# A change to a kernel

A Trainium2 kernel in raw Bass. Each change is traced through the code before it is run; then its result is given, and at the end why.

## The inputs

The reference program's inputs, by name, type and shape:

~~~text
x: float32 [8, 256, 512]
ctx_2048: float32 [8, 256, 512]
mask_BxSxS2_ff0: float32 [8, 256, 256]
g_xattn: float32 [1]
g_ffn: float32 [1]
L0_xattn_wq: float32 [512, 512]
L0_xattn_bq: float32 [512]
L0_xattn_wk: float32 [512, 512]
L0_xattn_bk: float32 [512]
L0_xattn_wv: float32 [512, 512]
L0_xattn_bv: float32 [512]
L0_xattn_wo: float32 [512, 512]
L0_xattn_bo: float32 [512]
L0_ffn_w_gate: float32 [1408, 512]
L0_ffn_w_up: float32 [1408, 512]
L0_ffn_w_down: float32 [512, 1408]
L0_ffn_up_reorder_index: int32 [512]
L0_ffn_down_reorder_index: int32 [1408]
~~~

## The kernel

This version passes the check below. Parts that the changes do not touch are left out, as marked.

~~~python
from contextlib import ExitStack
import concourse.bass as bass
from concourse import mybir
F32 = mybir.dt.float32
BF16 = mybir.dt.bfloat16
FP16 = mybir.dt.float16
ALU = mybir.AluOpType
ACT = mybir.ActivationFunctionType
AX = mybir.AxisListType
P = 128
ROUND = 1.5 * 2.0**23
TWO20 = 2.0**20
# ... lines 13 to 16 left out
LEAD = 12
def need(eng, sem, count):
    if isinstance(count, int) and count <= 0:
        return
    eng.wait_ge(sem, count)
def need_alone(eng, passed, *waits):
    counts = [n if isinstance(n, int) else eng.to_reg(n) for _, n in waits]
    eng.wait_ge(*passed)
    for (sem, _), n in zip(waits, counts):
        need(eng, sem, n)
def build(nc, x, ctx_in, mask, g_xattn, g_ffn, wq, bq, wk, bk, wv, bv, wo, bo,
          w_gate, w_up, w_down, up_index, down_index, out):
    NB, N, C = x.shape
    L = ctx_in.shape[1]
    I = w_gate.shape[0]
    H = 16
    Dh = C // H
    NT = N // P
    CC = C // P
    IC = I // P
    LC = L // P
    HG = H // 4
    ISD = float(Dh) ** -0.5
    assert (NT, CC, LC, Dh, HG, SLOTS) == (2, 4, 2, 32, 4, H) and N == L == 256 and IC * P == I
    CHUNKS = [(0, 512), (512, 512), (1024, I - 1024)]
    NCH = len(CHUNKS)
# ... lines 43 to 49 stand in the diff
            return stack.enter_context(nc.sbuf_tensor(name, shape, dt))
        def sem(name):
            return stack.enter_context(nc.semaphore(name))
        wqT = sb("wqT", [P, CC, C], BF16)
        woT = sb("woT", [P, CC, C], BF16)
# ... lines 55 to 64 left out
        wd_scale = sb("wd_scale", [P, C])
        bq_col = sb("bq_col", [P, CC])
        bk_col = sb("bk_col", [P, CC])
# ... lines 68 to 70 left out
        w8_s = sb("w8_s", [P, 2, CC])
# ... lines 72 to 82 left out
        x_in = sb("x_in", [P, NT, C])
        c_in = sb("c_in", [P, NT, C])
        mask_sb = sb("mask_sb", [P, 2, NT, L])
# ... lines 86 to 97 stand in the diff
        ve = sb("ve", [P, NT])
        rstd = sb("rstd", [P, NT])
        xs = sb("xs", [P, 6, NT])
        prob = sb("prob", [P, 2, NT, L])
# ... lines 102 to 108 left out
        x2 = sb("x2", [P, NT, C])
# ... lines 110 to 118 left out
        ts_ = sb("ts", [P, 5, NT])
        mag = sb("mag", [P, 2, 512])
        q8 = sb("q8", [P, NT * I], BF16)
        centred = q8[:, 0:2 * NT * C].bitcast(F32).rearrange("p (t c) -> p t c", t=NT)
        neg_mean = xs[:, 5, :]
# ... lines 124 to 130 stand in the diff
                for n in ("s0", "s1", "t0", "t1", "o", "a", "g", "u")]
        S_BANK, T_BANK, O_BANK, A_BANK, G_BANK, U_BANK = bank[0:2], bank[2:4], bank[4], bank[5], bank[6], bank[7]
# ... lines 133 to 144 stand in the diff
        u_scaled gu_ready t_ready t_scaled tT_ps tT_out_dve tT_out_act d_ps y2_ready out_ready stored""".split()
        s = {n: sem(n) for n in names}
        block = stack.enter_context(nc.Block())
        def ctxT(c):
            return c_in[:, c % 2, (c // 2) * L:(c // 2 + 1) * L]
        def k_bank(W, hf):
            return A_BANK if hf == 0 else O_BANK if W else G_BANK
# ... lines 152 to 154 left out
        def pieces(name, act=None):
            return [e for e in range(len(PRO)) if PRO[e][0] == name and (act is None or by_act(e) == act)]
        PRO_ACT = sum(by_act(e) for e in range(len(PRO)))
        PRO_DVE = len(PRO) - PRO_ACT
# ... lines 159 to 167 stand in the diff
            return isinstance(b, int) and b == 0
        def unit_of(w):
            if w < IC:
                return wgT, wg_scale, w, C, w
# ... lines 172 to 185 left out
        def _(sp):
            def load8(name, w):
                sp.dma_start(raw8[name], w.rearrange("(c p) i -> p c i", p=P)).then_inc(s[f"w{name}_loaded"], 16)
            load8("q", wq)
            load8("k", wk)
            def step(b, par, A):
# ... lines 192 to 195 left out
                sp.dma_start(x_in[:, :, :], x[bass.ds(b, 1)].rearrange("o (t p) c -> p (o t) c", p=P)).then_inc(s["x_loaded"], 16)
                if not first_step(b):
                    need_alone(sp, (s["wq_loaded"], 16), (s["v_ps"], 2 * b))
                sp.dma_start(c_in[:, :, :], ctx_in[bass.ds(b, 1)].rearrange("o (t p) c -> p (o t) c", p=P)).then_inc(s["ctx_loaded"], 16)
                if first_step(b):
                    load8("v", wv)
# ... lines 202 to 219 stand in the diff
                step(b, b % 2, True)
            sp.wait_ge(s["stored"], 16 * NB)
        @block.gpsimd
        def _(pool):
            for name in ("out_ready",):
# ... lines 225 to 235 left out
            def load_unit(w):
                if w < 2 * IC:
# ... lines 238 to 240 left out
                    pool.indirect_dma_start(unit_raw(w), None, src, bass.IndirectOffsetOnAxis(ap=index[:, c:c + 1], axis=0)).then_inc(s[f"wf_loaded_{w % 4}"], 16)
# ... lines 242 to 247 left out
            def step(b, par, A, OLD, D, W):
                B2 = b - 2
                for slot in range(SLOTS):
# ... lines 251 to 266 left out
                    if A and slot == 0:
                        need_alone(pool, (s["pow_const"], 1), (s["x_moments"], b + 1))
                        pool.tensor_scalar(ve[:, :], mv[:, :, 1], EPS_LN, None, ALU.add).then_inc(s["x_var"], 1)
                        pool.wait_ge(s["x_var"], 2 * b + 1)
                        pool.tensor_tensor(rstd[:, :], ve[:, :], neg_half[:, :], ALU.pow).then_inc(s["x_var"], 1)
                    if D and OLD and slot == 1:
                        for t in range(NT):
                            pool.wait_ge(s["y_scaled"], 2 * B2 + t + 1)
                            pool.tensor_tensor(x2[:, t, :], rows[:, t, :], x_plus[:, par, t, :], ALU.add).then_inc(s["x2_ready"], 1)
                    if D and slot == 2:
                        need_alone(pool, (s["pow_const"], 1), (s["x2_moments"], b - 1))
                        pool.tensor_scalar(ve2[:, :], mv2[:, :, 1], EPS_LN, None, ALU.add).then_inc(s["x2_var"], 1)
                        pool.wait_ge(s["x2_var"], 2 * B2 + 1)
                        pool.tensor_tensor(rstd2[:, :], ve2[:, :], neg_half[:, :], ALU.pow).then_inc(s["x2_var"], 1)
                    if A and slot == 4:
                        if first_step(b):
                            pool.wait_ge(s["bias_ready"], 2)
                        pool.wait_ge(s["x_loaded"], 16 * (b + 1))
# ... lines 285 to 288 left out
                    if D and 6 <= slot < 6 + NT * NCH:
# ... lines 290 to 292 left out
                        if OLD:
                            pool.tensor_tensor(up[:, c % 2, 0:w], up[:, c % 2, 0:w], wu_scale[:, off:off + w], ALU.mult).then_inc(s["u_scaled"], 1)
                            pool.wait_ge(s["u_scaled"], 6 * B2 + c + 1)
                        pool.wait_ge(s["g_ready"], 1 + 6 * B2 + c + 1)
                        pool.tensor_tensor(up[:, c % 2, 0:w], gate[:, c % 2, 0:w], up[:, c % 2, 0:w], ALU.mult).then_inc(s["gu_ready"], 1)
# ... lines 298 to 304 stand in the diff
                    pool.wait_ge(s["stored"], 16 * (b - 1))
            step(0, 0, True, False, False, True)
            step(1, 1, True, True, False, True)
            for b in range(2, NB):
# ... lines 309 to 312 left out
        def _(act):
# ... lines 314 to 316 left out
            act.dma_start(bq_col[:, :], bq.rearrange("(c p) -> p c", p=P), allow_slow_non_contiguous=True).then_inc(s["small_loaded"], 16)
            act.dma_start(bk_col[:, :], bk.rearrange("(c p) -> p c", p=P), allow_slow_non_contiguous=True).then_inc(s["small_loaded"], 16)
            for n, g in enumerate((g_xattn, g_ffn)):
                act.dma_start(gates[:, n:n + 1], g.rearrange("(a n) -> a n", a=1).to_broadcast([P, 1])).then_inc(s["small_loaded"], 16)
            act.dma_start(bo_row[:, :], bo.rearrange("(a n) -> a n", a=1).to_broadcast([P, C])).then_inc(s["row_loaded"], 16)
            act.dma_start(bv_row[:, :], bv.rearrange("(a n) -> a n", a=1).to_broadcast([P, C])).then_inc(s["row_loaded"], 16)
            def pro_evac(name):
                for e in pieces(name, True):
                    o = PRO[e][1]
                    act.wait_ge(s["pro_turned"], e + 1)
# ... lines 327 to 335 left out
            act.wait_ge(s["small_loaded"], 64)
            act.activation(tgate[:, :], gates[:, :], ACT.Tanh).then_inc(s["tanh_ready"], 1)
            def step(b, par, A, NEW, OLD, D, W):
                B2 = b - 2
                def at_most(v, cap):
                    return min(v, cap) if isinstance(v, int) else v
                def mag_t(t, chunks):
                    act.wait_ge(s["t_scaled"], 8 * B2 + 4 * t + 4)
                    for k in chunks:
# ... lines 345 to 347 left out
                        act.activation(mag[:, J % 2, 0:w], t_sb[:, t, off:off + w], ACT.Abs, scale=ts_[:, 4, t:t + 1])
                        act.activation(t_sb[:, t, off:off + w], t_sb[:, t, off:off + w], ACT.Copy,
                                       scale=ts_[:, 3, t:t + 1]).then_inc(s["mag_ready"], 1)
                def mag_x2(t):
                    act.wait_ge(s["x2_scaled"], 5 * B2 + 5)
# ... lines 353 to 365 stand in the diff
                                   ACT.Copy).then_inc(s["ctxT_ready"], 1)
                for slot in range(SLOTS):
                    if first_step(b) and slot == 2:
                        pro_evac("v")
                    if first_step(b) and slot == 3:
                        round8("o", 1)
                    if first_step(b) and slot == 6:
                        act.wait_ge(s["wo_bc"], 1)
                        act.activation(wo_scale[:, :], O_BANK[:, :], ACT.Copy, scale=tgate[:, 0:1]).then_inc(s["wo_scale_ready"], 1)
                    if D and slot == 0:
                        act.wait_ge(s["oqT_ps"], b - 1)
# ... lines 377 to 383 stand in the diff
                        act.activation(turned[:, 2 * N:4 * N], A_BANK[:, :], ACT.Identity, bias=-ROUND).then_inc(s["xT_out_act"], 1)
                    if D and slot in (12, 14):
                        t = (slot - 12) // 2
                        act.wait_ge(s["tT_ps"], 1 + 2 * B2 + t + 1)
                        if t == 0:
                            act.wait_ge(s["q_ps"], at_most(2 * (b + 1), 2 * NB))
# ... lines 390 to 404 left out
                    if NEW if slot >= LEAD else OLD:
                        h = slot - LEAD if slot >= LEAD else slot + 4
                        hb = par if slot >= LEAD else 1 - par
                        act.wait_ge(s["masked"], n + 1)
# ... lines 409 to 415 left out
                    if NEW if slot > LEAD else OLD:
                        act.wait_ge(s["turned_ps"], n)
                        if isinstance(b, int) and n == 1:
                            act.wait_ge(s["pro_turned"], 4)
# ... lines 420 to 422 left out
                    if OLD and slot % 4 == 1:
# ... lines 424 to 426 left out
                        act.activation(oT[:, g, :], O_BANK[:, 0:N], ACT.Copy).then_inc(s["oT_ready"], 1)
                    if A and slot in (0, 1):
                        ctxT_out(slot)
                    if OLD and slot == 15:
                        act.wait_ge(s["o_scaled"], 4 * b)
                        for t in range(NT):
                            ins = act.activation(rows[:, t, :], rows[:, t, :], ACT.Identity, bias=ROUND,
# ... lines 434 to 440 stand in the diff
                            act.wait_ge(s["tT_ps"], 1 + 2 * B2)
                        for t in range(NT):
                            ins = act.activation(centred[:, t, :], x_in[:, t, :], ACT.Identity, bias=neg_mean[:, t:t + 1])
# ... lines 444 to 451 left out
                        mag_x2(0)
                        mag_x2(1)
# ... lines 454 to 464 stand in the diff
                        act.wait_ge(s["g_ready"], 1 + 6 * B2 + c + 1)
                        act.wait_ge(s["t_ready"], 1 + 6 * B2 + c)
                        act.activation(th[:, 0:w], gate[:, c % 2, 0:w], ACT.Tanh, scale=0.5).then_inc(s["tanh_done"], 1)
                    for u in W and wf_steps(b, slot) or []:
# ... lines 469 to 494 left out
        def _(pe):
# ... lines 496 to 498 left out
            def pro_turn(name):
                for e in pieces(name):
# ... lines 501 to 508 left out
                    else:
                        pe.wait_ge(s["w8_ints"], 1 if name == "q" else 2)
                        for o in range(2):
                            for c in range(CC):
                                ins = pe.transpose(half(pro_bank(e))[:, (o * CC + c) * P:(o * CC + c + 1) * P],
                                                   ints8[:, (2 * piece + o) * C + c * P:(2 * piece + o) * C + (c + 1) * P], ident_h[:, :])
                    ins.then_inc(s["pro_turned"], 1)
            pro_turn("k")
# ... lines 517 to 531 stand in the diff
                    else:
                        pe.wait_ge(s["q_scaled"], 2 * b + 1)
# ... lines 534 to 537 left out
                    ins.then_inc(s["q_ps"], 1)
                for slot in range(SLOTS):
                    n = 16 * b + slot - LEAD
                    hp = slot % 2
                    if first_step(b) and slot == 1:
                        pro_turn("v")
                    if first_step(b) and slot == 4:
# ... lines 545 to 551 stand in the diff
                        ins.then_inc(s["wo_bc"], 1)
                    if first_step(b) and slot == 6:
# ... lines 554 to 561 stand in the diff
                        for lc in range(LC):
                            for t in range(NT):
                                ins = pe.transpose(T_BANK[1 - hp][:, lc * N + t * P:lc * N + (t + 1) * P],
# ... lines 565 to 575 left out
                    if A and slot in (0, 1):
                        if slot == 0:
                            pe.wait_ge(s["ctx_loaded"], 16 * (b + 1))
                            need(pe, s["o_normed"], 2 * (b - 1))
                        else:
                            pe.wait_ge(s["ctxT_ready"], 2 * b + 1)
# ... lines 582 to 585 left out
                        ins.then_inc(s["ctxT_ps"], 1)
                    if OLD and slot % 4 == 1:
                        g = slot // 4
                        pe.wait_ge(s["turned_out"], 16 * (b - 1) + 4 * g + 4)
                        if g == 0:
# ... lines 591 to 597 stand in the diff
                            pe.wait_ge(s["sx_ready"], b + 1)
                        for lc in range(LC):
                            for j in range(4):
                                ins = pe.matmul(O_BANK[32 * j:32 * j + 32, 0:N],
# ... lines 602 to 612 left out
                    if OLD and slot == 14:
                        pe.wait_ge(s["oT_ready"], 4 * b)
                        if A:
                            pe.wait_ge(s["v_ready"], 2 * b + 2)
# ... lines 617 to 626 left out
                    if A and slot == 6:
# ... lines 628 to 630 left out
                        for t in range(NT):
                            ins = pe.matmul(O_BANK[:, N + t * P:N + (t + 1) * P], ones[:, :], diag[:, t, :], start=True, stop=True,
                                            skip_group_check=True)
# ... lines 634 to 647 left out
                    if A and slot in (2, 3):
                        hf = slot - 2
                        if hf == 0:
                            pe.wait_ge(s["ctxT_ready"], 2 * b + 2)
# ... lines 652 to 659 left out
                        ins.then_inc(s["k_ps"], 1)
                    if A and slot in (10, 11):
                        lt = slot - 10
                        if lt == 0:
                            pe.wait_ge(s["q_scaled"], 2 * b + 2)
# ... lines 665 to 669 left out
                        ins.then_inc(s["v_ps"], 1)
                    if A and slot in (4, 5):
# ... lines 672 to 678 stand in the diff
                            for t in range(NT):
                                ins = pe.transpose(A_BANK[:, c * N + t * P:c * N + (t + 1) * P],
                                                   centred[:, t, (2 * hf + c) * P:(2 * hf + c + 1) * P], ident[:, :])
                        ins.then_inc(s["xT_ps"], 1)
# ... lines 683 to 691 stand in the diff
                        for t, bk_ in enumerate((U_BANK, G_BANK)):
                            for c in range(CC):
# ... lines 694 to 696 left out
                    if D and 5 <= slot < 5 + NT * NCH:
                        c6 = slot - 5
                        t, (off, w) = c6 // NCH, CHUNKS[c6 % NCH]
# ... lines 700 to 706 stand in the diff
                                ins = pe.matmul(bk_[:, 0:w], x2T[:, c, t * P:(t + 1) * P], wT[:, c, off:off + w], start=(c == 0),
                                                stop=(c == CC - 1))
                            ins.then_inc(s[done], 1)
                    if A and slot == 7:
# ... lines 711 to 739 left out
        def _(dve):
# ... lines 741 to 754 left out
                dve.tensor_scalar(ints8, raw8[name].rearrange("p c i -> p (c i)"), ROUND, None, ALU.subtract).then_inc(s["w8_ints"], 1)
# ... lines 756 to 771 left out
            dve.wait_ge(s["small_loaded"], 64)
            dve.tensor_scalar(bq_col[:, :], bq_col[:, :], ISD, None, ALU.mult).then_inc(s["bias_ready"], 1)
            dve.wait_ge(s["row_loaded"], 32)
            dve.wait_ge(s["tanh_ready"], 1)
            dve.tensor_scalar(bo_row[:, :], bo_row[:, :], tgate[:, 0:1], None, ALU.mult).then_inc(s["bias_ready"], 1)
            pro_evac("q")
            def to_fp8(*jobs):
                for J, m, v, dst, w in jobs:
                    dve.wait_ge(s["mag_ready"], J + 1)
                    dve.scalar_tensor_tensor(v, m[:, 0:w], M_LEAST, v, ALU.max, ALU.add).then_inc(s["sum_ready"], 1)
                for J, m, v, dst, w in jobs:
# ... lines 783 to 787 left out
                    dve.scalar_tensor_tensor(dst, m[:, 0:w], M_LEAST, v, ALU.max, ALU.subtract).then_inc(s["q8_ready"], 1)
            def step(b, par, A, NEW, OLD, D, W):
                B2 = b - 2
                def at_most(v, cap):
                    return min(v, cap) if isinstance(v, int) else v
                def q_scale(hf):
                    dve.wait_ge(s["q_ps"], 2 * b + hf + 1)
                    if hf == 0:
# ... lines 796 to 817 stand in the diff
                        need(dve, s["pv_done"], 4 * (b - 1))
                    dve.tensor_tensor(v_sb[:, par, lt, :], V_BANK[lt][:, :], bv_row[:, :], ALU.add).then_inc(s["v_ready"], 1)
                def t_chunk(c):
# ... lines 821 to 825 left out
                    dve.scalar_tensor_tensor(t_sb[:, t, off:off + w], th[:, 0:w], 1.0, up[:, c % 2, 0:w], ALU.add,
                                             ALU.mult).then_inc(s["t_ready"], 1)
                def t_to_fp8(t, chunks):
                    if t == 0 and 0 in chunks:
                        dve.wait_ge(s["xT_ps"], at_most(2 * (b + 1), 2 * NB))
                        dve.wait_ge(s["tT_ps"], 1 + 2 * B2)
# ... lines 832 to 844 stand in the diff
                    if first_step(b) and slot == 2:
                        pro_evac("v")
# ... lines 847 to 854 left out
                    if A and slot == 0:
                        dve.wait_ge(s["x_loaded"], 16 * (b + 1))
# ... lines 857 to 864 left out
                        dve.tensor_scalar(neg_mean[:, :], mv[:, :, 0], -1.0, None, ALU.mult).then_inc(s["x_neg_mean"], 1)
                    if D and slot == 0:
                        dve.wait_ge(s["oqT_ps"], b - 1)
                        dve.wait_ge(s["d_ps"], 1 + 2 * B2)
                        dve.tensor_scalar(turned[:, 0:2 * N], G_BANK[:, :], ROUND, None, ALU.subtract).then_inc(s["oq_out_dve"], 1)
                    n = 16 * b + slot - LEAD
# ... lines 871 to 877 stand in the diff
                                                           -1.0, 3.4e38, ALU.add, ALU.min, neg_max[:, hp, t:t + 1])
                        ins.then_inc(s["masked"], 1)
                    if A and slot == 5:
                        dve.wait_ge(s["xT_ps"], 2 * b + 1)
                        need(dve, s["y_ps"], 2 * (b - 1))
                        dve.tensor_scalar(turned[:, 0:2 * N], A_BANK[:, :], ROUND, None, ALU.subtract).then_inc(s["xT_out_dve"], 1)
# ... lines 884 to 887 left out
                    if A and slot == 7:
                        dve.wait_ge(s["sx_ps"], b + 1)
                        dve.tensor_copy(sx_row[:, :], O_BANK[:, N:2 * N]).then_inc(s["sx_ready"], 1)
                    if D and slot in (12, 14):
                        t = (slot - 12) // 2
                        dve.wait_ge(s["tT_ps"], 1 + 2 * B2 + t + 1)
                        if t == 0:
                            dve.wait_ge(s["q_ps"], at_most(2 * (b + 1), 2 * NB))
                        else:
                            dve.wait_ge(s["d_ps"], 1 + 2 * B2 + 1)
                        dve.tensor_copy(turned[:, 0:8 * P], half(G_BANK)).then_inc(s["tT_out_dve"], 1)
                    if A and slot in (11, 12):
                        v_out(slot - 11)
                    if OLD and slot in (14, 15):
                        t = slot - 14
                        if t == 0:
                            dve.wait_ge(s["exped"], 16 * b)
                            dve.reciprocal(rinv[:, :], row_sum[:, 1 - par, :]).then_inc(s["sums_inv"], 1)
# ... lines 906 to 917 left out
                    if D and 6 <= slot < 6 + NT * NCH:
# ... lines 919 to 922 left out
                        dve.scalar_tensor_tensor(gate[:, c % 2, 0:w], G_BANK[:, 0:w], x2s[:, 5, t:t + 1], wg_scale[:, off:off + w],
                                                 ALU.mult, ALU.mult).then_inc(s["g_ready"], 1)
                        if not OLD:
                            dve.wait_ge(s["u_ps"], 1 + 6 * B2 + c + 1)
                            dve.scalar_tensor_tensor(up[:, c % 2, 0:w], U_BANK[:, 0:w], x2s[:, 5, t:t + 1], wu_scale[:, off:off + w],
                                                     ALU.mult, ALU.mult).then_inc(s["u_ready"], 1)
                    for u in W and wf_steps(b, slot) or []:
                        if u < W_UNITS:
# ... lines 931 to 936 left out
                            dve.tensor_scalar(wf_s[:, p4:p4 + 1], wf_max[:, p4:p4 + 1], 1.0 / 448.0, None, ALU.mult).then_inc(s["wf_scaled"], 1)
                            dve.wait_ge(s["wf_scaled"], k0 + 2)
                            dve.reciprocal(wf_r[:, p4:p4 + 1], wf_s[:, p4:p4 + 1]).then_inc(s["wf_scaled"], 1)
                            dve.tensor_scalar(diag_w[:, p4, :], ident[:, :], wf_s[:, p4:p4 + 1], None, ALU.mult).then_inc(s["wf_diag"], 1)
                            dve.wait_ge(s["wf_scaled"], k0 + 3)
                            dve.tensor_scalar(wf_r20[:, p4:p4 + 1], wf_r[:, p4:p4 + 1], TWO20, None, ALU.mult).then_inc(s["wf_scaled"], 1)
# ... lines 943 to 947 left out
                        if u >= 2:
                            v = u - 2
                            dstT, _, i, width, _ = unit_of(v)
                            dve.wait_ge(s["wf_turned"], v + 1)
                            nt_ = min(8, width // P)
# ... lines 953 to 959 stand in the diff
                    if D and slot == 1:
                        for t, bk_ in enumerate((U_BANK, G_BANK)):
                            dve.wait_ge(s["y_ps"], 2 * B2 + t + 1)
                            dve.scalar_tensor_tensor(rows[:, t, :], bk_[:, :], os_[:, 1, t:t + 1], wo_scale[:, :], ALU.mult,
                                                     ALU.mult).then_inc(s["y_scaled"], 1)
                        if not OLD:
                            dve.wait_ge(s["stored"], 16 * B2)
                            for t in range(NT):
                                dve.wait_ge(s["y_scaled"], 2 * B2 + t + 1)
                                dve.tensor_tensor(x2[:, t, :], rows[:, t, :], x_plus[:, par, t, :], ALU.add).then_inc(s["x2_ready"], 1)
                    if A and slot == 2:
# ... lines 971 to 974 left out
                        dve.tensor_tensor(xs[:, 1, :], xs[:, 0, :], rstd[:, :], ALU.mult).then_inc(s["x_scaled"], 1)
                        dve.wait_ge(s["x_scaled"], 5 * b + 2)
                        dve.tensor_scalar(xs[:, 2, :], xs[:, 1, :], 1.0 / 127.0, EPS_Q, ALU.mult, ALU.max).then_inc(s["x_scaled"], 1)
                        dve.wait_ge(s["x_scaled"], 5 * b + 3)
                        dve.reciprocal(xs[:, 3, :], xs[:, 2, :])
                        dve.tensor_scalar(xs[:, 1, :], xs[:, 2, :], ISD, None, ALU.mult).then_inc(s["x_scaled"], 1)
                        dve.wait_ge(s["x_scaled"], 5 * b + 4)
                        dve.tensor_tensor(xs[:, 4, :], xs[:, 3, :], rstd[:, :], ALU.mult).then_inc(s["x_scaled"], 1)
# ... lines 983 to 991 left out
                    if D and slot == 3:
# ... lines 993 to 999 left out
                        dve.tensor_scalar(x2s[:, 1, :], x2s[:, 0, :], 1.0 / 448.0, None, ALU.mult).then_inc(s["x2_scaled"], 1)
                        dve.tensor_scalar(x2s[:, 2, :], x2s[:, 0, :], 1.0 / 448.0 / TWO20, None, ALU.mult).then_inc(s["x2_scaled"], 1)
                        dve.wait_ge(s["x2_scaled"], 5 * B2 + 3)
# ... lines 1003 to 1010 stand in the diff
                            ins = dve.tensor_scalar(diag[:, t, :], ident[:, :], xs[:, 1, t:t + 1], None, ALU.mult)
# ... lines 1012 to 1019 stand in the diff
                        t_to_fp8(0, (0, 1) if slot == 10 else (2,))
                    if D and slot in (12, 13):
                        t_to_fp8(1, (0, 1) if slot == 12 else (2,))
                    if D and slot == 5 + NT * NCH:
# ... lines 1024 to 1031 stand in the diff
                        k0 = 8 * B2 + 4 * t
                        dve.tensor_reduce(ts_[:, 0, t:t + 1], t_sb[:, t, :], AX.X, ALU.max, apply_absolute_value=True).then_inc(s["t_scaled"], 1)
                        dve.wait_ge(s["t_scaled"], k0 + 1)
                        dve.tensor_scalar(ts_[:, 1, t:t + 1], ts_[:, 0, t:t + 1], 1.0 / 448.0, None, ALU.mult).then_inc(s["t_scaled"], 1)
                        dve.tensor_scalar(ts_[:, 2, t:t + 1], ts_[:, 0, t:t + 1], 1.0 / 448.0 / TWO20, None, ALU.mult).then_inc(s["t_scaled"], 1)
                        dve.wait_ge(s["t_scaled"], k0 + 3)
                        dve.reciprocal(ts_[:, 3:5, t:t + 1], ts_[:, 1:3, t:t + 1]).then_inc(s["t_scaled"], 1)
# ... lines 1039 to 1053 stand in the diff
                step(b, b % 2, True, True, True, True, False)
            step(NB, 0, False, False, True, True, False)
            step(NB + 1, 1, False, False, False, True, False)
# ... lines 1057 to 1078 left out
~~~

## The check

Each version is built for the chip and then run in the instruction-level simulator with its race detector on. The run must end, and the outputs must be finite and agree with the reference within bounds. A version can fail by a data race, a semaphore race, a deadlock, NaN or inf, wrong values, a read of memory that it has not written, or a refusal by the build. The simulator fills memory that was never written with NaN and refuses most reads of bytes that still belong to an earlier tile.

## Change 1, to the kernel above

~~~diff
--- before.py
+++ after.py
@@ -43,7 +43,6 @@
     W_UNITS = 2 * IC + CC
     JOBS_W = 2 * IC + CC * NCH
     JOBS = NT + NT * NCH
-    REP = 16 * 16
     assert JOBS_W % 2 == 0 and JOBS % 2 == 0
     with ExitStack() as stack:
         def sb(name, shape, dt=F32):
@@ -86,12 +85,11 @@
         x_plus = sb("x_plus", [P, 2, NT, C])
         xq = sb("xq", [P, NT, C], BF16)
         turned = sb("turned", [P, IC * P], BF16)
-        hi = sb("hi", [P, CC, N], FP16)
-        lo = sb("lo", [P, CC, N], FP16)
-        qf = sb("qf", [P, 2, N])
+        y2 = sb("y2", [P, C])
+        raw_o = sb("raw_o", [P, CC, C])
         sx_row = sb("sx_row", [P, N])
-        kk = sb("kk", [P, 2, H, L], FP16)
-        qq = sb("qq", [P, 2, H, N], FP16)
+        kf = sb("kf", [P, 2, CC, L])
+        qf = sb("qf", [P, 2, CC, N])
         v_sb = sb("v_sb", [P, 2, LC, C])
         stats = sb("stats", [P, NT, 6])
         mv = sb("mv", [P, NT, 2])
@@ -124,7 +122,6 @@
         ve2, rstd2 = var2[:, 0, :], var2[:, 1, :]
         xT = turned[:, 0:CC * N].rearrange("p (c n) -> p c n", c=CC)
         tT = turned[:, :].rearrange("p (c n) -> p c n", c=IC)
-        y2 = qf[:, :, :].rearrange("p a b -> p (a b)")
         diag_w = th[:, 0:4 * P].rearrange("p (a b) -> p a b", a=4)
         up_h = up[:, :, :].rearrange("p a b -> p (a b)").bitcast(BF16)
         bank = [stack.enter_context(nc.psum_tensor(f"bank_{n}", [P, 512], F32))
@@ -133,12 +130,12 @@
         V_BANK = (A_BANK, O_BANK)
         def half(bk_):
             return bk_[:, :].bitcast(BF16)
-        names = """x_loaded ctx_loaded mask_loaded small_loaded row_loaded wq_loaded wk_loaded wv_loaded wo_loaded wf_loaded_0 wf_loaded_1
+        names = """x_loaded ctx_loaded mask_loaded_0 mask_loaded_1 small_loaded row_loaded wq_loaded wk_loaded wv_loaded wo_loaded wf_loaded_0 wf_loaded_1
         wf_loaded_2 wf_loaded_3 index_loaded
         consts_zero consts pow_const bias_ready tanh_ready w8_scaled w8_rounded w8_ints pro_turned pro_out_act pro_out_dve
         wo_diag wo_bc wo_scale_ready wf_scaled wf_diag wf_turned wf_out_dve wf_out_act
         x_stats x_moments x_neg_mean x_var x_centred x_plus_ready x_scaled x_rounded xT_ps xT_out_dve xT_out_act x_diag sx_ps
-        sx_ready ctxT_ps ctxT_ready k_ps k_hi k_lo q_ps q_scaled q_hi q_lo k_stacked q_stacked v_ps v_ready
+        sx_ready ctxT_ps ctxT_ready k_ps k_ready q_ps q_scaled q_ready v_ps v_ready
         scored masked exped turned_ps turned_out pv_done oT_ready sums_inv
         o_ps o_normed o_scaled o_rounded oqT_ps oq_out_dve oq_out_act y_ps y_scaled x2_ready x2_stats x2_moments x2_var
         x2_centred x2_scaled mag_ready mag_floored pool_sum_ready sum_ready q8_ready x2T_ps x2T_ready g_ps u_ps g_ready u_ready tanh_done
@@ -159,9 +156,9 @@
         def pro_bank(e):
             return (S_BANK + T_BANK)[e % 4]
         raw8 = {"k": probT[:, :, :, :].rearrange("p a b c -> p (a b c)"),
-                "v": qq[:, 1, :, :].rearrange("p h n -> p (h n)").bitcast(F32),
-                "q": kk[:, 1, :, :].rearrange("p h n -> p (h n)").bitcast(F32),
-                "o": qq[:, 0, :, :].rearrange("p h n -> p (h n)").bitcast(F32)}
+                "v": qf[:, :, :, :].rearrange("p a c n -> p (a c n)"),
+                "q": kf[:, :, :, :].rearrange("p a c n -> p (a c n)"),
+                "o": raw_o[:, :, :].rearrange("p c i -> p (c i)")}
         raw8 = {name: r.rearrange("p (c i) -> p c i", c=CC) for name, r in raw8.items()}
         ints8 = rows[:, :, :].rearrange("p t c -> p (t c)").bitcast(BF16)
         def first_step(b):
@@ -202,18 +199,7 @@
                     load8("o", wo)
                     sp.wait_ge(s["wq_loaded"], 16)
                 need_alone(sp, (s["wq_loaded"], 16), (s["masked"], 16 * (b - 1)))
-                sp.dma_start(mask_sb[:, par, :, :], mask[bass.ds(b, 1)].rearrange("o (t p) l -> p (o t) l", p=P)).then_inc(s["mask_loaded"], 16)
-                for name, stack_, rows_of in (("k", kk, ((0, 2), (1, 3))), ("q", qq, ((0, 1), (2, 3)))):
-                    for part, part_rows, ready in ((hi, rows_of[0], s[name + "_hi"]), (lo, rows_of[1], s[name + "_lo"])):
-                        free = [(s["scored"], 16 * (b - 1))] if name == "k" and part is hi else []
-                        need_alone(sp, (s["wq_loaded"], 16), *free, (ready, 2 * b + 2))
-                        if first_step(b) and name == "q" and part is hi:
-                            sp.wait_ge(s["w8_ints"], 2)
-                            sp.wait_ge(s["pro_turned"], pieces("v")[-1] + 1)
-                        for r in part_rows:
-                            for j in range(4):
-                                sp.dma_start(stack_[32 * r:32 * r + 32, par, j:H:4, :],
-                                             part[32 * j:32 * j + 32, :, :]).then_inc(s[name + "_stacked"], 16)
+                sp.dma_start(mask_sb[:, par, :, :], mask[bass.ds(b, 1)].rearrange("o (t p) l -> p (o t) l", p=P)).then_inc(s[f"mask_loaded_{par}"], 16)
             step(0, 0, True)
             step(1, 1, True)
             for b in range(2, NB):
@@ -298,7 +284,7 @@
                     if D and OLD and slot in (13, 15):
                         t = (slot - 13) // 2
                         pool.wait_ge(s["y2_ready"], 1 + 2 * B2 + t + 1)
-                        pool.tensor_tensor(x2[:, t, :], x2[:, t, :], y2, ALU.add).then_inc(s["out_ready"], 1)
+                        pool.tensor_tensor(x2[:, t, :], x2[:, t, :], y2[:, :], ALU.add).then_inc(s["out_ready"], 1)
                 if D:
                     pool.wait_ge(s["out_ready"], 1 + 2 * (b - 1))
                     pool.dma_start(out[bass.ds(b - 2, 1)].rearrange("o (t p) c -> p (o t) c", p=P), x2[:, :, :]).then_inc(s["stored"], 16)
@@ -353,13 +339,13 @@
                     act.wait_ge(s["q8_ready"], JOBS_W + JOBS * B2 + t - 1)
                     act.activation(mag[:, t, :], rows[:, t, :], ACT.Abs, scale=x2s[:, 4, t:t + 1])
                     act.activation(rows[:, t, :], rows[:, t, :], ACT.Copy, scale=x2s[:, 3, t:t + 1]).then_inc(s["mag_ready"], 1)
-                def k_high(hf):
+                def k_out(hf):
                     act.wait_ge(s["k_ps"], 2 * b + hf + 1)
-                    need(act, s["q_stacked"], REP * b)
+                    need(act, s["scored"], 16 * (b - 1))
                     for o in range(2):
-                        ins = act.activation(hi[:, 2 * hf + o, :], k_bank(W, hf)[:, o * L:(o + 1) * L], ACT.Identity,
+                        ins = act.activation(kf[:, par, 2 * hf + o, :], k_bank(W, hf)[:, o * L:(o + 1) * L], ACT.Identity,
                                              bias=bk_col[:, 2 * hf + o:2 * hf + o + 1])
-                    ins.then_inc(s["k_hi"], 1)
+                    ins.then_inc(s["k_ready"], 1)
                 def ctxT_out(hf):
                     act.wait_ge(s["ctxT_ps"], 2 * b + hf + 1)
                     act.activation(c_in[:, :, hf * L:(hf + 1) * L], A_BANK[:, :].rearrange("p (c l) -> p c l", c=2),
@@ -377,7 +363,7 @@
                         act.wait_ge(s["d_ps"], 1 + 2 * B2)
                         act.activation(turned[:, 2 * N:4 * N], U_BANK[:, :], ACT.Identity, bias=-ROUND).then_inc(s["oq_out_act"], 1)
                     if A and slot == 4:
-                        k_high(1)
+                        k_out(1)
                     if A and slot == 6:
                         act.wait_ge(s["xT_ps"], 2 * b + 2)
                         need(act, s["y_ps"], 2 * (b - 1))
@@ -434,7 +420,7 @@
                                                  scale=os_[:, 2, t:t + 1])
                         ins.then_inc(s["o_rounded"], 1)
                     if A and slot == 3:
-                        k_high(0)
+                        k_out(0)
                     if A and slot == 0:
                         act.wait_ge(s["x_neg_mean"], b + 1)
                         if not (isinstance(b, int) and b < 2):
@@ -454,11 +440,10 @@
                     if A and slot in (7, 8):
                         hf = slot - 7
                         act.wait_ge(s["q_scaled"], 2 * b + hf + 1)
-                        act.wait_ge(s["k_stacked"], REP * (b + 1))
                         for o in range(2):
-                            ins = act.activation(hi[:, 2 * hf + o, :], qf[:, o, :], ACT.Identity,
+                            ins = act.activation(qf[:, par, 2 * hf + o, :], qf[:, par, 2 * hf + o, :], ACT.Identity,
                                                  bias=bq_col[:, 2 * hf + o:2 * hf + o + 1])
-                        ins.then_inc(s["q_hi"], 1)
+                        ins.then_inc(s["q_ready"], 1)
                     if D and 6 <= slot < 6 + NT * NCH:
                         c = slot - 6
                         w = CHUNKS[c % NCH][1]
@@ -517,15 +502,18 @@
             pro_turn("q")
             def step(b, par, A, NEW, OLD, D, W):
                 B2 = b - 2
-                def score(slot):
+                def score_pair(slot):
                     n = 16 * b + slot - LEAD
                     h = (slot + 4) % SLOTS
                     hb = 1 - par if slot < LEAD else par
-                    need(pe, s["masked"], n - 1)
+                    need(pe, s["masked"], n)
                     for t in range(NT):
-                        ins = pe.matmul(S_BANK[slot % 2][:, t * L:(t + 1) * L], qq[:, hb, h, t * P:(t + 1) * P], kk[:, hb, h, :],
-                                        start=(t == 0), stop=True, skip_group_check=True)
-                    ins.then_inc(s["scored"], 1)
+                        for i in range(2):
+                            c, r = (h + i) // 4, 32 * ((h + i) % 4)
+                            ins = pe.matmul(S_BANK[(slot + i) % 2][:, t * L:(t + 1) * L], qf[r:r + 32, hb, c, t * P:(t + 1) * P],
+                                            kf[r:r + 32, hb, c, :], start=(t == 0), stop=True, skip_group_check=True)
+                            if t == NT - 1:
+                                ins.then_inc(s["scored"], 1)
                 def project_q(hf):
                     if hf == 0:
                         pe.wait_ge(s["xT_out_act"], b + 1)
@@ -545,7 +533,7 @@
                         pro_turn("o")
                     if first_step(b) and slot == 5:
                         pe.wait_ge(s["wo_diag"], 1)
-                        pe.wait_ge(s["k_lo"], 2)
+                        pe.wait_ge(s["k_ready"], 2)
                         for c in range(CC):
                             ins = pe.matmul(O_BANK[:, c * P:(c + 1) * P], ones[:, :], y2[:, c * P:(c + 1) * P], start=True, stop=True,
                                             skip_group_check=True)
@@ -554,8 +542,8 @@
                         pe.wait_ge(s["pro_out_act"], PRO_ACT)
                         pe.wait_ge(s["pro_out_dve"], PRO_DVE)
                         pe.wait_ge(s["wo_scale_ready"], 1)
-                    if NEW if slot >= LEAD else OLD and slot < LEAD - 1:
-                        score(slot + 1)
+                    if slot % 2 == 1 and (NEW if slot >= LEAD else OLD and slot < LEAD - 1):
+                        score_pair(slot + 1)
                     if NEW if slot > LEAD else OLD:
                         pe.wait_ge(s["exped"], n)
                         need(pe, s["turned_out"], n - 2)
@@ -591,7 +579,7 @@
                             pe.wait_ge(s["v_ready"], 2 * b)
                         need(pe, s["oT_ready"], 4 * (b - 1) + g)
                         if A and W and g == 1:
-                            pe.wait_ge(s["k_lo"], 2 * b + 2)
+                            pe.wait_ge(s["k_ready"], 2 * b + 2)
                         if A and g == 3:
                             pe.wait_ge(s["v_ready"], 2 * b + 2)
                         if A and g == 2:
@@ -672,7 +660,7 @@
                         hf = slot - 4
                         if hf == 0:
                             pe.wait_ge(s["x_rounded"], b + 1)
-                            pe.wait_ge(s["k_lo"], 2 * b + 1)
+                            pe.wait_ge(s["k_ready"], 2 * b + 1)
                         else:
                             pe.wait_ge(s["xT_out_dve"], b + 1)
                         for c in range(2):
@@ -683,9 +671,8 @@
                     if A and slot == 6:
                         project_q(0)
                     if NEW and slot == LEAD - 1:
-                        pe.wait_ge(s["k_stacked"], REP * (b + 1))
-                        pe.wait_ge(s["q_stacked"], REP * (b + 1))
-                        score(slot + 1)
+                        pe.wait_ge(s["q_ready"], 2 * b + 2)
+                        score_pair(slot + 1)
                     if D and slot == 0:
                         pe.wait_ge(s["oq_out_dve"], b - 1)
                         pe.wait_ge(s["oq_out_act"], b - 1)
@@ -700,7 +687,7 @@
                         if c6 == 0:
                             pe.wait_ge(s["x2T_ready"], b - 1)
                             if A:
-                                pe.wait_ge(s["k_lo"], 2 * b + 2)
+                                pe.wait_ge(s["k_ready"], 2 * b + 2)
                         for bk_, wT, free, done in ((G_BANK, wgT, "g_ready", "g_ps"), (U_BANK, wuT, "u_ready", "u_ps")):
                             pe.wait_ge(s[free], 1 + 6 * B2 + c6)
                             for c in range(CC):
@@ -796,22 +783,12 @@
                         dve.wait_ge(s["sx_ready"], b + 1)
                         if first_step(b):
                             dve.wait_ge(s["wo_bc"], 1)
-                        if not (isinstance(b, int) and b < 2):
-                            dve.wait_ge(s["out_ready"], 1 + 2 * B2)
-                    else:
-                        dve.wait_ge(s["q_lo"], 2 * b + 1)
+                        need(dve, s["scored"], 16 * (b - 1))
                     for o in range(2):
                         c = 2 * hf + o
-                        ins = dve.scalar_tensor_tensor(qf[:, o, :], A_BANK[:, o * N:(o + 1) * N], w8_s[:, 0, c:c + 1], sx_row[:, :],
+                        ins = dve.scalar_tensor_tensor(qf[:, par, c, :], A_BANK[:, o * N:(o + 1) * N], w8_s[:, 0, c:c + 1], sx_row[:, :],
                                                        ALU.mult, ALU.mult)
                     ins.then_inc(s["q_scaled"], 1)
-                def q_low(hf):
-                    dve.wait_ge(s["q_hi"], 2 * b + hf + 1)
-                    for o in range(2):
-                        c = 2 * hf + o
-                        ins = dve.scalar_tensor_tensor(lo[:, c, :], qf[:, o, :], bq_col[:, c:c + 1], hi[:, c, :], ALU.add,
-                                                       ALU.subtract)
-                    ins.then_inc(s["q_lo"], 1)
                 def v_out(lt):
                     dve.wait_ge(s["v_ps"], 2 * b + lt + 1)
                     if lt == 0:
@@ -832,13 +809,6 @@
                     to_fp8(*[(JOBS_W + JOBS * B2 + NT + NCH * t + k, mag[:, (NT + NCH * t + k) % 2, :],
                               t_sb[:, t, off:off + w], q8[:, t * I + off:t * I + off + w], w)
                              for k, (off, w) in enumerate(CHUNKS) if k in chunks])
-                def k_low(hf):
-                    dve.wait_ge(s["k_hi"], 2 * b + hf + 1)
-                    for o in range(2):
-                        c = 2 * hf + o
-                        ins = dve.scalar_tensor_tensor(lo[:, c, :], k_bank(W, hf)[:, o * L:(o + 1) * L], bk_col[:, c:c + 1], hi[:, c, :],
-                                                       ALU.add, ALU.subtract)
-                    ins.then_inc(s["k_lo"], 1)
                 def x2_to_fp8(t):
                     to_fp8((JOBS_W + JOBS * B2 + t, mag[:, t, :], rows[:, t, :], xq[:, t, :], C))
                 for slot in range(SLOTS):
@@ -871,7 +841,7 @@
                     hp = slot % 2
                     if NEW if slot >= LEAD else OLD:
                         hb = par if slot >= LEAD else 1 - par
-                        masks = [(s["mask_loaded"], 16 * (b + 1))] if slot == LEAD else []
+                        masks = [(s[f"mask_loaded_{par}"], 16 * (b // 2 + 1))] if slot == LEAD else []
                         need_alone(dve, (s["consts"], 3), (s["scored"], n + 1), (s["turned_ps"], n - 1), *masks)
                         for t in range(NT):
                             ins = dve.tensor_tensor_reduce(prob[:, hp, t, :], S_BANK[hp][:, t * L:(t + 1) * L], mask_sb[:, hb, t, :],
@@ -953,7 +923,6 @@
                             dve.tensor_copy(dstT[:, 0:nt_, i * P:(i + 1) * P],
                                             half(G_BANK)[:, 0:nt_ * P].rearrange("p (c o) -> p c o", o=P)).then_inc(s["wf_out_dve"], 1)
                     if A and slot == 8:
-                        q_low(0)
                         q_scale(1)
                     if D and 7 <= slot < 6 + NT * NCH:
                         t_chunk(slot - 7)
@@ -1003,8 +972,6 @@
                         dve.reciprocal(x2s[:, 3:5, :], x2s[:, 1:3, :]).then_inc(s["x2_scaled"], 1)
                         dve.wait_ge(s["x2_var"], 2 * (b - 1))
                         dve.tensor_tensor(x2s[:, 5, :], x2s[:, 1, :], rstd2[:, :], ALU.mult).then_inc(s["x2_scaled"], 1)
-                    if A and slot == 3:
-                        k_low(0)
                     if A and slot == 4:
                         need(dve, s["sx_ps"], b)
                         for t in range(NT):
@@ -1012,8 +979,6 @@
                         ins.then_inc(s["x_diag"], 1)
                     if D and slot == 4:
                         x2_to_fp8(0)
-                    if A and slot == 4:
-                        k_low(1)
                     if D and slot == 4:
                         x2_to_fp8(1)
                     if D and slot in (10, 11):
@@ -1024,8 +989,6 @@
                         t_chunk(NT * NCH - 1)
                     if A and slot == 7:
                         q_scale(0)
-                    if A and slot == 9:
-                        q_low(1)
                     if D and slot in (9, 11):
                         t = (slot - 9) // 2
                         dve.wait_ge(s["t_ready"], 1 + 6 * B2 + NCH * (t + 1))
@@ -1039,15 +1002,12 @@
                     if D and slot in (13, 15):
                         t = (slot - 13) // 2
                         dve.wait_ge(s["d_ps"], 1 + 2 * B2 + t + 1)
-                        if t == 0:
-                            dve.wait_ge(s["q_hi"], at_most(2 * (b + 1), 2 * NB))
-                        else:
-                            dve.wait_ge(s["out_ready"], 1 + 2 * B2 + 1)
-                        dve.scalar_tensor_tensor(y2, G_BANK[:, :], ts_[:, 1, t:t + 1], wd_scale[:, :], ALU.mult,
+                        dve.wait_ge(s["out_ready"], 1 + 2 * B2 + t)
+                        dve.scalar_tensor_tensor(y2[:, :], G_BANK[:, :], ts_[:, 1, t:t + 1], wd_scale[:, :], ALU.mult,
                                                  ALU.mult).then_inc(s["y2_ready"], 1)
                         if not OLD:
                             dve.wait_ge(s["y2_ready"], 1 + 2 * B2 + t + 1)
-                            dve.tensor_tensor(x2[:, t, :], x2[:, t, :], y2, ALU.add).then_inc(s["out_ready"], 1)
+                            dve.tensor_tensor(x2[:, t, :], x2[:, t, :], y2[:, :], ALU.add).then_inc(s["out_ready"], 1)
             step(0, 0, True, True, False, False, True)
             step(1, 1, True, True, True, False, True)
             for b in range(2, NB):
~~~

### Trace

1. The diff in order.
 - `REP` goes.
 - `hi`, `lo`, `kk`, `qq` go; `kf`, `qf` become fp32 `[P, 2, 4, 256]`; `y2` and `raw_o` become separate tensors.
 - The `y2` alias of `qf` goes.
 - `mask_loaded` splits in two; `k_ready` and `q_ready` replace the hi, lo and stacked semaphores.
 - `raw8` v, q, o move to `qf`, `kf`, `raw_o`.
 - SP loses the stacking DMAs and their waits.
 - Pool names `y2[:, :]`.
 - ACT: `k_out` writes `kf`, slots 7 and 8 update `qf` in place.
 - PE: `score_pair` issues two heads at odd slots; `k_lo` waits become `k_ready`.
 - DVE: `q_scale` writes `qf[par]`, `q_low` and `k_low` go, and the mask and `y2` waits change.

2. Space and shapes. Removed bytes per partition: 2048 + 2048 + 2048 + 16384 + 16384 = 38912. Added: 2048 (`y2`) + 8192 (`raw_o`) + 8192 (`kf`) + 8192 (`qf`) = 26624. Use falls. Each raw view holds 2·4·256 = 2048 fp32 = CC·C, so the `(c i)` split fits.

3. Does `k_out` overwrite raw q in `kf` while it is still read? DVE reads raw q up to the `ints8` instruction that increments `w8_ints`. PE `pro_turn("q")` waits for `w8_ints` 1 and precedes `step`, so `k_ps` follows it, and `k_out(0)` waits for `k_ps`. Raw v in `qf`: `pro_turn("v")` at PE slot 1 waits for `w8_ints` 2, `project_q(0)` is at slot 6, and `q_scale(0)` waits for `q_ps`. Ordered. `raw_o` has no second tenant, so the removed SP waits for `w8_ints` 2 and `pro_turned` protected only the old `qq` bytes.

4. `kf` and `qf` reuse. Batch b−2 is read by score indices 16(b−2) to 16(b−2)+15, so its last count is 16(b−1). `k_out` and `q_scale(0)` both need `scored` 16(b−1). For b=2 that is 16, after all of batch 0. `q_scale(1)` follows on DVE. ACT's in-place bias waits for `q_scaled` 2b+hf+1. PE waits for `q_ready` 2b+2 before `score_pair(12)`. For k, PE passes `k_ready` 2b+2 at slot 5 in step 0 (before `wo_bc`), at g=1 in step 1, and at `c6 == 0` later. Closed.

5. Head indexing. Slot 11 calls `score_pair(12)`: n=16b, h=0, hb=par. Slot 13: n=16b+2, h=2. Slot 15 passes 16: n=16b+4, h=4, hb=par because 16 ≥ LEAD. Next step slot 1: n=16b+6, h=6, hb=1−par. Slot 9: h=14, 15. Slot 11 is excluded by `slot < LEAD - 1`, so nothing is scored twice. For h=6, chunk 1 at rows 64 and 96 gives channel 32h under `c*128+r`. The even head goes to bank s0 and the odd one to s1, matching DVE's `hp`.

6. PSUM flags and row tiles. The issue order is bank s0 t0 from row r, bank s1 t0 from row r+32, s0 t1, s1 t1. `start` at t=0 clears each bank; t=1 finds clear bits in its own 256 columns and overwrites. The Trainium skill's PSUM page says two row tiles must not write one bank at once: within a pair the banks differ. The next pair waits for `masked` n, so both DVE readers are finished and no earlier write is in flight. The increments sit on each bank's last matmul, and the TensorE page gives program-order completion, so `scored` n+1 means head n.

7. Can `need(pe, s["masked"], n)` now deadlock? At odd slot s PE requires the mask of slot s itself, so DVE must finish slot s−1. DVE's mask at s waits for `turned_ps` n_s−1, which PE made at slot s−1. Middle trip: at PE slot 9, DVE slot 8 holds `q_scale(1)`, which needs the second `q_ps`; its placement after slot 6 lies in left-out lines. `g_ps` for DVE slot 8 came at PE slot 7. At PE slot 7, DVE slot 6 needs `g_ps` from PE slot 5. At PE slot 5, DVE slot 4 needs ACT's magnitudes, and `k_out(1)` needs PE slot 3. At PE slot 15, DVE slot 14 needs `o_ps` from PE slot 14.

8. The tightest trip is PE slot 13: DVE slot 12 needs `v_ps` from PE slot 11 and `tT_ps` for t=0. The PE lines for `tT_ps` are left out. Its fp8 input ends at DVE slot 11, so slot 12 is available, but the slot is unprinted. At slot 1, DVE slot 0 needs `oqT_ps`; PE slot 0 waits for `oq_out_dve`, so that transpose is already issued by then. No printed line closes a cycle.

9. Bank readers after `k_low` is removed. A_BANK is overwritten by xT after `k_ready` 2b+1, and the only reader of k half 0 is now `k_out(0)`. Half 1 in O_BANK or G_BANK is covered by `k_ready` 2b+2. Did `k_lo` also cover DVE's `y_scaled` read of U_BANK before `c6 == 0`? `x2T_ready` depends on x2, which depends on `y_scaled`, so it remains ordered.

10. Mask semaphores. b=0 waits for `mask_loaded_0` 16, b=1 for `mask_loaded_1` 16, b=2 for `mask_loaded_0` 32. The b=2 DMA waits for `masked` 16, which follows DVE's wait on the b=0 load. Two DMAs on one of these semaphores are never open together, although without the stacking waits the b=0 and b=1 loads may overlap; they have separate names. `c_in` keeps `v_ps` 2b. The `x_in` waits of the four left-out lines are unchanged and cannot be judged.

11. `y2`. At step 0 PE reads it after `wo_diag`, and DVE passes `wo_bc` in `q_scale(0)`, long before slot 13 of step 2. There the wait is `out_ready` 1+2B2+t: 1 for t=0 and 2 for t=1, so Pool's (or DVE's) read of the previous content is finished. Slices of the new tensor are legal, and the bare uses shown are changed to `y2[:, :]`.

12. Operand legality. `qf[r:r+32]` and `kf[r:r+32]` start in the same quadrant, at 0, 32, 64 or 96, which the Trainium skill's TensorE page allows. Both are fp32, and 256 output columns fit a bank. No tile position is passed for row 96; how the builder derives it is not shown, and that is a residual build risk.

13. Weighing. No certain fault appears. The riskiest new access is the pair's write into both S banks, closed by `need(pe, s["masked"], n)`; that stricter wait is also the main deadlock risk, through the unprinted `tT_ps` slot. The forecast is a pass.

Verdict before the run: it passes the check (chance of passing: 77 in 100).

### Result

The version passed the check. It also gave the right result on a Trainium2 chip.

## Why change 1 passed

A near version failed with a semaphore race:

~~~text
SemaphoreRace: DVE (I-6535) waits for semaphore $102 mask_loaded >= 16, which can be met by SP (I-60) (incremented it to 16) and also by SP (I-69) (incremented it to 32): on hardware the wait may pass after either.
~~~

From that version to this one:

~~~diff
--- before.py
+++ after.py
@@ -131,5 +131,5 @@
         def half(bk_):
             return bk_[:, :].bitcast(BF16)
-        names = """x_loaded ctx_loaded mask_loaded small_loaded row_loaded wq_loaded wk_loaded wv_loaded wo_loaded wf_loaded_0 wf_loaded_1
+        names = """x_loaded ctx_loaded mask_loaded_0 mask_loaded_1 small_loaded row_loaded wq_loaded wk_loaded wv_loaded wo_loaded wf_loaded_0 wf_loaded_1
         wf_loaded_2 wf_loaded_3 index_loaded
         consts_zero consts pow_const bias_ready tanh_ready w8_scaled w8_rounded w8_ints pro_turned pro_out_act pro_out_dve
@@ -200,5 +200,5 @@
                     sp.wait_ge(s["wq_loaded"], 16)
                 need_alone(sp, (s["wq_loaded"], 16), (s["masked"], 16 * (b - 1)))
-                sp.dma_start(mask_sb[:, par, :, :], mask[bass.ds(b, 1)].rearrange("o (t p) l -> p (o t) l", p=P)).then_inc(s["mask_loaded"], 16)
+                sp.dma_start(mask_sb[:, par, :, :], mask[bass.ds(b, 1)].rearrange("o (t p) l -> p (o t) l", p=P)).then_inc(s[f"mask_loaded_{par}"], 16)
             step(0, 0, True)
             step(1, 1, True)
@@ -842,5 +842,5 @@
                     if NEW if slot >= LEAD else OLD:
                         hb = par if slot >= LEAD else 1 - par
-                        masks = [(s["mask_loaded"], 16 * (b + 1))] if slot == LEAD else []
+                        masks = [(s[f"mask_loaded_{par}"], 16 * (b // 2 + 1))] if slot == LEAD else []
                         need_alone(dve, (s["consts"], 3), (s["scored"], n + 1), (s["turned_ps"], n - 1), *masks)
                         for t in range(NT):
~~~

The place that could break is the mask handshake. SP no longer runs the stacking loop, whose last wait was `(ready, 2 * b + 2)` on `q_lo`, so nothing of that loop stands between the batch 0 and batch 1 mask loads. For b=1, `16 * (b - 1)` is 0, and `need` skips it. The batch 1 load can therefore be issued before DVE's slot 12 wait for batch 0.

With one `mask_loaded`, I-60 raises it to 16 and I-69 to 32, and the message says that the wait for 16 can be met by either. The deciding rule is the message's, and the Trainium skill's DMA page adds that when two DMAs in flight share one semaphore, a wait for the first one's count can pass before it has fully landed, and advises one semaphore per in-flight slot. Here `s[f"mask_loaded_{par}"]` separates them. Batches 0, 1 and 2 wait for 16, 16 and 32, and the batch 2 load first needs `masked` 16, which follows DVE's batch 0 wait.

In the passing kernel the first score also waited for `q_stacked`, fed by SP DMAs issued after the mask load. That pacing likely protected the old wait; no printed line makes SP wait for the mask itself.

The other main risk, both S banks written by one pair, is held by `need(pe, s["masked"], n)`.

The trace in hindsight. The forecast was right. One statement in step 3 is false, though its conclusion stands: `pro_turn("v")` cannot wait for `w8_ints` 2. That count belongs to "o", whose `round8("o", 1)` ACT reaches only at slot 3, after `pro_evac("v")` at slot 2 has waited for the turned v. Raw v in `qf` is protected by PE's program order, since `pro_turn("v")` at slot 1 precedes `project_q(0)` at slot 6, and by the `q_ps` wait in `q_scale(0)`. Step 10 decided it: it saw that without the stacking waits "the b=0 and b=1 loads may overlap" and that they have separate names, with counts 16, 16 and 32, which recount correctly.

Steps 7 and 8 rested partly on left-out lines: the slot of `tT_ps`, the second `q_ps`, and the `o_ps` that DVE slot 14 needs. Step 10 left the `x_in` waits open. The passing run settles the deadlock doubt and, in step 12, the build's acceptance of row 96. The chip run gave the right result with those operands. Step 13 named the S banks as the riskiest access and did not rank the mask semaphore, where the near version failed.

To carry over. When a change removes waits from a queue that issues DMAs, check for each semaphore it increments whether the next load can now be issued both before the wait on the previous one and before the previous load has landed; if so, a wait that counts only the previous load can be met by two increments unless the buffers have separate semaphores.
